# Starting the second panel and the strip split of u inside the first phase, with new semaphore accounting for z

A Trainium2 kernel in raw Bass, reviewed for correctness before it was run.

## The reference

~~~python
import numpy as np
import jax
import jax.numpy as jnp
def _softmax(x, axis=-1):
    return jax.nn.softmax(x, axis=axis)
def _gelu(x):
    return jax.nn.gelu(x, approximate=True)
def _silu(x):
    return jax.nn.silu(x)
def _sigmoid(x):
    return jax.nn.sigmoid(x)
def _layernorm(x, axis=-1, eps=1e-05):
    m = jnp.mean(x, axis=axis, keepdims=True)
    v = jnp.var(x, axis=axis, keepdims=True)
    return (x - m) / jnp.sqrt(v + eps)
def _scatter_add(tgt, idx, src, axis=0):
    return tgt.at[idx].add(src)
def _segment_sum(src, seg, n):
    return jax.ops.segment_sum(src, seg, n)
kernel_name = 'mk_adj_resnorm_d1_adj_r2_fb550d'
def setup_inputs(seed: int=0):
    np.random.seed(seed)
    _w = jnp.asarray
    def _rec_inputs():
        import jax
        import jax.numpy as jnp
        _gk = jax.random.key(seed)
        x = 7.22e-05 + 1 * jax.random.normal(jax.random.fold_in(_gk, 1), (2048, 512), jnp.float32)
        _w = (1.0 + jnp.arange(2048, dtype=jnp.float32)) ** (-0.5)
        _w = _w / _w.mean()
        _pij = jnp.clip(0.000976562 * _w[:, None] * _w[None, :], 0.0, 1.0)
        _a = jax.random.uniform(jax.random.fold_in(_gk, 2), (2048, 2048)) < _pij
        _a = jnp.logical_or(_a, jnp.swapaxes(_a, -1, -2))
        _a = jnp.logical_or(_a, jnp.eye(2048, dtype=bool))
        _af = _a.astype(jnp.float32)
        _d = jnp.maximum(_af.sum(-1), 1.0) ** (-0.5)
        _af = _af * _d[..., :, None] * _d[..., None, :]
        adj = _af
        return (x, adj)
    x, adj = _rec_inputs()
    def _L0_gnn_setup():
        import jax, jax.numpy as jnp
        import numpy as np
        N = 4096
        D = 512
        def adjacent_mat(adj):
            adj = adj + jnp.eye(adj.shape[0], dtype=adj.dtype)
            deg = jnp.sum(adj, axis=1)
            dinv = jnp.where(deg > 0, deg ** (-0.5), 0.0).astype(adj.dtype)
            return dinv[:, None] * adj * dinv[None, :]
        key = jax.random.key(seed)
        k1, k2 = jax.random.split(key)
        x = jax.random.normal(k1, (N, D), dtype=jnp.float32)
        Coefficient2 = 1e-08 * jnp.ones((N, N), dtype=jnp.float32)
        A = jax.random.uniform(k2, (N, N), dtype=jnp.float32)
        return {'x': x, 'Coefficient2': Coefficient2, 'A': A}
    _L0_gnn_all = _L0_gnn_setup()
    _L0_gnn_in = {k: v for k, v in _L0_gnn_all.items() if k in ()}
    del _L0_gnn_all
    return {'x': x, 'adj': adj}
def reference(x, adj):
    import jax
    import jax.numpy as jnp
    def _L0_gnn_ref(x, Coefficient2, A):
        import jax, jax.numpy as jnp
        import numpy as np
        N = 4096
        D = 512
        def adjacent_mat(adj):
            adj = adj + jnp.eye(adj.shape[0], dtype=adj.dtype)
            deg = jnp.sum(adj, axis=1)
            dinv = jnp.where(deg > 0, deg ** (-0.5), 0.0).astype(adj.dtype)
            return dinv[:, None] * adj * dinv[None, :]
        A_c = jax.lax.stop_gradient(A)
        adj = adjacent_mat((A_c + A_c.T) * 0.5)
        y = Coefficient2 @ adj
        y = y @ x
        return y
    x = _layernorm(x + _L0_gnn_ref(x, adj, adj), axis=-1)
    return x
_drawn_inputs = setup_inputs
def setup_inputs(seed=0):
    import zlib
    import numpy as np
    out = dict(_drawn_inputs(seed))
    spreads = {}
    factors = {}
    for name, (base, spread) in spreads.items():
        noise = np.random.default_rng([zlib.crc32(name.encode()), seed]).standard_normal(out[name].shape)
        drawn = base * np.exp(spread * noise) if base else spread * noise
        out[name] = jnp.asarray(drawn.astype(out[name].dtype))
    for name, factor in factors.items():
        out[name] = (out[name] * factor).astype(out[name].dtype)
    return out
~~~

## The kernel before

This version passed the check below.

~~~python
def build(nc, x, adj, out):
    from contextlib import ExitStack
    import concourse.bass as bass
    from concourse import mybir
    F32, F32R, BF16 = mybir.dt.float32, mybir.dt.float32r, mybir.dt.bfloat16
    ALU = mybir.AluOpType
    ACT = mybir.ActivationFunctionType
    AX = mybir.AxisListType
    P = 128
    N, D = x.shape
    NB = N // P
    G = 4
    NR = NB - G
    CB = 4
    NC = NB // CB
    DEPTH = 4
    LOTS = 6
    FIRST_M, CS_AFTER = 1, 1
    LEFT = [3, 3, 3, 3, 4, 4] + [5] * (NB - 6)
    FIRST_SUM, FIRST_HIGH, FIRST_LOW = {0: (0, 1), 1: (3,)}, {0: (0, 1), 1: (2, 3)}, {1: (1,), 2: (2, 3)}
    LATE = 4
    EPS = 1e-5
    TINY = 1e-30
    F = 4
    S = 32
    NS = P // S
    NT = NB // NS
    SPAN = N // NS
    a_rows_strips = adj.rearrange("(m u q) (s c) -> m s q u c", u=NS, q=S, c=SPAN)
    a_cols_strips = adj.rearrange("(s t b) (m c) -> m s b t c", s=NS, b=S, c=P)
    a_rows = adj.rearrange("(b p) n -> b p n", p=P)
    a_cols = adj.rearrange("(k p) (m c) -> m p k c", p=P, c=P)
    x_rows = x.rearrange("(b p) d -> b p d", p=P)
    out_rows = out.rearrange("(b p) d -> b p d", p=P)
    ctx = ExitStack()
    with ctx:
        place = [16640]
        def at(name, shape, dt, offset):
            return nc.alloc_sbuf_tensor_at(name, shape, dt, offset=offset)
        def sb(name, shape, dt):
            size = F
            for n in shape[1:]:
                size *= n
            offset = place[0]
            place[0] += -(-size // 32) * 32
            return at(name, shape, dt, offset), offset
        def sem(name):
            return ctx.enter_context(nc.semaphore(name))
        u_hi, u_hi_at = sb("u_hi", [P, NB, D], F32R)
        u_lo, u_lo_at = sb("u_lo", [P, NB, D], F32R)
        u_raw = at("u_raw", [P, NB, D], F32, u_lo_at)
        UT = NB // 2
        un = at("un", [P, 2, D], F32, u_hi_at + UT * D * F)
        un_lo = at("un_lo", [P, 3, D], F32R, u_hi_at + (UT + 2) * D * F)
        un_hi = at("un_hi", [P, 3, D], F32R, u_hi_at + (UT + 5) * D * F)
        z, z_at = sb("z", [P, 2, NB, D], F32R)
        z_hi, z_lo = z[:, 0], z[:, 1]
        z_hi_at, z_lo_at = z_at, z_at + NB * D * F
        w0_hi = at("w0_hi", [P, LOTS, G, P], F32R, z_hi_at)
        w0_lo = at("w0_lo", [P, LOTS, G, P], F32R, z_lo_at)
        x_slots = [at(f"x_slots{h}", [P, 2, D], F32, where + LOTS * G * P * F) for h, where in
                   enumerate((z_hi_at, z_lo_at))]
        x_in = [x_slots[h][:, n] for h in range(2) for n in range(2)]
        rows_x = at("rows_x", [P, DEPTH - 2, NB, P], F32, z_hi_at + NB // 2 * D * F)
        cols_x = at("cols_x", [P, DEPTH - 2, NB, P], F32, z_lo_at + NB // 2 * D * F)
        w_hi, w_hi_at = sb("w_hi", [P, 2, NB, P], F32R)
        w_lo, w_lo_at = sb("w_lo", [P, 2, NB, P], F32R)
        at_first = at("at_first", [P, NB, P], F32, w_lo_at + NB * P * F)
        junk = at("junk", [P, 2, NB, P], BF16, w_hi_at + NB * P * F)
        rows, _ = sb("rows", [P, 2, NB, P], F32)
        cols, _ = sb("cols", [P, 2, NB, P], F32)
        row_strips = [rows[:, h].rearrange("p b c -> p (b c)").rearrange("p (u c) -> p u c", c=SPAN) for h in range(2)]
        col_acc, col_acc_at = sb("col_acc", [P, NB, P], F32)
        z_raw = at("z_raw", [P, 2, 2, D], F32R, col_acc_at)
        x_res = at("x_res", [P, 2, D], F32, col_acc_at)
        y_out = at("y_out", [P, 2, D], F32, col_acc_at + 2 * D * F)
        ident, _ = sb("ident", [P, P], F32)
        ident2, _ = sb("ident2", [P, P], F32)
        ones, _ = sb("ones", [P, 1], F32)
        mhalf, _ = sb("mhalf", [P, 1], F32)
        row_sum, _ = sb("row_sum", [P, 2, NB], F32)
        deg_part, _ = sb("deg_part", [P, NB], F32)
        deg, _ = sb("deg", [P, NB], F32)
        deg_pos, _ = sb("deg_pos", [P, NB], F32)
        deg_safe, _ = sb("deg_safe", [P, NB], F32)
        deg_pow, _ = sb("deg_pow", [P, NB], F32)
        dinv, _ = sb("dinv", [P, NB], F32)
        dinv_half, _ = sb("dinv_half", [P, NB], F32)
        stats, _ = sb("stats", [P, 2, 6], F32)
        mean_var, _ = sb("mean_var", [P, 2, 2], F32)
        var_eps, _ = sb("var_eps", [P, 2], F32)
        rstd, _ = sb("rstd", [P, 2], F32)
        ps = ctx.enter_context(nc.psum_tensor("ps", [P, 8, CB * P], F32))
        acc0 = [ps[:, m] for m in range(G)]
        tp = [ps[:, n].rearrange("p (b c) -> p b c", c=P) for n in (G, G + 1)]
        csum = ps[:, G + 2]
        acc = [ps[:, G + 3], ps[:, G + 2]]
        s_const = sem("constants_made")
        s_ident = sem("ident_made")
        s_rx = [sem(f"row_and_x_loaded{s}") for s in range(4)]
        s_c = [sem(f"col_part_loaded{s}") for s in range(4)]
        s_r0 = [sem(f"row0_half_loaded{h}") for h in range(2)]
        s_c0 = [sem(f"col0_half_loaded{h}") for h in range(2)]
        s_x0 = sem("x0_loaded")
        s_t0 = sem("g0_transposed")
        s_diag0 = sem("g0_diag_added")
        s_add0 = sem("g0_chunk_added")
        s_hi0 = sem("g0_hi_ready")
        s_lo0 = sem("g0_lo_ready")
        s_hiw = sem("g0_mirror_hi_ready")
        s_rsum = sem("row_summed")
        s_cnext = sem("col_acc_next_made")
        s_cmid = sem("col_acc_near_made")
        s_cacc = sem("col_acc_made")
        s_ones = sem("col_sum_in_psum")
        s_dpart = sem("deg_part_made")
        s_deg = sem("deg_made")
        s_safe = sem("deg_safe_made")
        s_pos = sem("deg_pos_made")
        s_pow = sem("deg_pow_made")
        s_dinv = sem("dinv_made")
        s_dhalf = sem("dinv_half_made")
        s_uh = sem("u_hi_ready")
        s_ul = sem("u_lo_ready")
        s_prod = sem("g0_step_done")
        s_used = sem("g0_u_used")
        s_row = [sem(f"row_loaded{s}") for s in range(2)]
        s_col = [sem(f"col_loaded{s}") for s in range(2)]
        s_row2 = [sem(f"row_loaded_again{s}") for s in range(2)]
        s_xres = [sem(f"xres_loaded{s}") for s in range(2)]
        s_out = [sem(f"out_stored{s}") for s in range(2)]
        s_un = sem("u_made")
        s_ustrip = [sem(f"u_in_strips{s}") for s in range(2)]
        s_uhs = sem("u_strips_hi_ready")
        s_uls = sem("u_strips_lo_ready")
        s_zstrip = [sem(f"z_in_strips{s}") for s in range(2)]
        s_at = sem("at_made")
        s_tr = sem("row0_transposed")
        s_evac = sem("row0_copied")
        s_diag = sem("diag_added")
        s_w = sem("w_summed")
        s_hi = sem("hi_ready")
        s_lo = sem("lo_ready")
        s_mm = sem("panel_done")
        s_zh = sem("z_hi_ready")
        s_zl = sem("z_lo_ready")
        s_res = sem("residual_added")
        s_stat = sem("stats_made")
        s_var = sem("var_made")
        s_veps = sem("var_eps_made")
        s_rstd = sem("rstd_made")
        s_y = sem("y_normalised")
        block = ctx.enter_context(nc.Block())
        def piece(t, k, b0, b1):
            slot, shift = k % DEPTH, 0
            if k >= NB - DEPTH:
                slot, shift = 2 + k % 2, k - DEPTH * ((k - NB + DEPTH) // 2)
            of = ((rows, cols), (rows_x, cols_x))[slot // 2][t]
            return of[:, slot % 2, b0 - shift:b1 - shift, :]
        def chunks_of(k):
            return [(b, min(b + CB, NB)) for b in range(k, NB, CB)]
        def mirrored(k):
            return NR <= k < NB - 1
        def chunk_at(k):
            return sum(len(chunks_of(j)) + mirrored(j) for j in range(k))
        def chunk_end(k):
            return chunk_at(k) + len(chunks_of(k))
        def row_x_count(k):
            return 32 * (k // 4 + (k % 4 > 0))
        def col_count(k):
            return 16 * (k // 4 + (k % 4 > 0))
        def pieces_of(k):
            cs = chunks_of(k)
            if len(cs) == 1:
                return [(k, NB, chunk_end(k))]
            first = (len(cs) + 1) // 2
            return [(k, cs[first - 1][1], chunk_at(k) + first), (cs[first][0], NB, chunk_end(k))]
        def pieces_end(k):
            return sum(len(pieces_of(j)) for j in range(k + 1))
        HALF = NB // 2
        @block.sync
        def _(sp):
            def load_first():
                for h in range(2):
                    sp.dma_start(rows[:, 0, HALF * h:HALF * h + HALF].rearrange("p b c -> p (b c)"),
                                 a_rows[0, :, HALF * h * P:(HALF * h + HALF) * P]).then_inc(s_r0[h], 16)
                for h in range(2):
                    b = max(1, HALF * h)
                    sp.dma_start(piece(1, 0, b, HALF * h + HALF), a_cols[0, :, b:HALF * h + HALF]).then_inc(s_c0[h], 16)
                sp.dma_start(x_in[0], x_rows[0]).then_inc(s_x0, 16)
            def load_step(k):
                if k >= DEPTH:
                    sp.wait_ge(s_t0, chunk_end(k - DEPTH))
                if DEPTH <= k < NB - DEPTH:
                    sp.wait_ge(s_rsum, pieces_end(k - DEPTH))
                    sp.wait_ge(s_cacc, k - DEPTH + 1)
                    sp.wait_ge(s_lo0, k - DEPTH + 1)
                sp.dma_start(piece(0, k, k, NB).rearrange("p b c -> p (b c)"),
                             a_rows[k, :, k * P:N]).then_inc(s_rx[k % 4], 16)
                if k == DEPTH:
                    sp.wait_ge(s_lo, NC)
                if k < NB - 1:
                    sp.dma_start(piece(1, k, k + 1, NB), a_cols[k, :, k + 1:NB]).then_inc(s_c[k % 4], 16)
                if k >= 4:
                    sp.wait_ge(s_ul, k - 3)
                    sp.wait_ge(s_un, k - 3)
                sp.dma_start(x_in[k % 4], x_rows[k]).then_inc(s_rx[k % 4], 16)
            def place_of(k):
                return S * (k // NT), NS * (k % NT)
            def u_to_strips(k):
                part, tile = place_of(k)
                sp.wait_ge(s_un, k + 1)
                for a in range(NS):
                    sp.dma_start(u_raw[part:part + S, tile + a], un[S * a:S * a + S, k % 2]).then_inc(s_ustrip[k % 2], 16)
            def z_to_strips(n, m):
                part, tile = place_of(m)
                sp.wait_ge(s_zl, n + 1)
                for a in range(NS):
                    sp.dma_start(z[part:part + S, :, tile + a].bitcast(F32), z_raw[S * a:S * a + S, n % 2].bitcast(F32)).then_inc(
                        s_zstrip[n % 2], 16)
            def load_row_strips(m, slot, signal):
                for s in range(NS):
                    sp.dma_start(row_strips[slot][S * s:S * s + S], a_rows_strips[m, s]).then_inc(signal, 16)
            def load_col_strips(p):
                for s in range(NS):
                    sp.dma_start(cols[S * s:S * s + S, p % 2], a_cols_strips[p, s]).then_inc(s_col[p % 2], 16)
            def slot_free(k):
                sp.wait_ge(s_t0, chunk_end(k))
                sp.wait_ge(s_rsum, pieces_end(k))
                sp.wait_ge(s_cacc, k + 1)
                sp.wait_ge(s_lo0, k + 1)
            load_first()
            for k in range(1, NB):
                if k >= LATE:
                    u_to_strips(k - LATE)
                load_step(k)
            slot_free(NB - 2 * DEPTH)
            load_row_strips(1, 0, s_row[0])
            u_to_strips(NB - LATE)
            slot_free(NB - 2 * DEPTH + 1)
            load_col_strips(1)
            for k in range(NB - LATE + 1, NB):
                u_to_strips(k)
            load_col_strips(2)
            made = [0] + list(range(NR, NB)) + list(range(1, NR))
            for p in range(1, NR):
                sp.wait_ge(s_at, NC * p)
                if p < NR - 1:
                    load_row_strips(p + 1, 0, s_row[0])
                else:
                    load_row_strips(0, 0, s_row2[0])
                if p < NR - 2:
                    sp.wait_ge(s_lo, NC * p + NC)
                    load_col_strips(p + 2)
                if p == NR - 1:
                    sp.wait_ge(s_w, NC * NR)
                    load_row_strips(1, 1, s_row2[1])
                for n in {1: (0, 1), 2: (2, 3, 4, 5)}.get(p, (p + G - 1,)):
                    z_to_strips(n, made[n])
            z_to_strips(NB - 1, NR - 1)
            sp.wait_ge(s_zstrip[0], 64 * (NB // 2))
            for j in range(2):
                sp.dma_start(x_res[:, j], x_rows[j]).then_inc(s_xres[j], 16)
            def next_panel(q, j):
                sp.wait_ge(s_at, NC * (NR + q))
                load_row_strips(q + 2, j, s_row2[j])
                sp.wait_ge(s_res, q + 1)
                sp.dma_start(x_res[:, j], x_rows[q + 2]).then_inc(s_xres[j], 16)
                store(q, j)
            def store(q, j):
                sp.wait_ge(s_y, q + 1)
                sp.dma_start(out_rows[q], y_out[:, j]).then_inc(s_out[j], 16)
            with sp.Fori(0, NB // 2 - 1) as i:
                for j in range(2):
                    next_panel(2 * i + j, j)
            for j in range(2):
                store(NB - 2 + j, j)
            for j in range(2):
                sp.wait_ge(s_out[j], 16 * (NB // 2))
        @block.gpsimd
        def _(pool):
            nc.gpsimd.memset(ones[:], 1.0).then_inc(s_const, 1)
            nc.gpsimd.memset(ident[:], 0.0).then_inc(s_const, 1)
            nc.gpsimd.memset(ident2[:], 0.0).then_inc(s_const, 1)
            nc.gpsimd.memset(mhalf[:], -0.5).then_inc(s_const, 1)
            nc.gpsimd.memset(col_acc[:], 0.0).then_inc(s_const, 1)
            pool.wait_ge(s_const, 5)
            for t, v in ((ident, 1.0), (ident2, 2.0)):
                nc.gpsimd.affine_select(out=t[:], in_=t[:], compare_op=ALU.not_equal, fill=v, base=0,
                                        pattern=[[-1, P]], channel_multiplier=1).then_inc(s_ident, 1)
            def invert_root(k):
                pool.wait_ge(s_safe, k + 1)
                nc.gpsimd.tensor_tensor(deg_pow[:, k:k + 1], deg_safe[:, k:k + 1], mhalf[:],
                                        ALU.pow).then_inc(s_pow, 1)
                pool.wait_ge(s_pow, k + 1)
                pool.wait_ge(s_pos, k + 1)
                nc.gpsimd.tensor_tensor(dinv[:, k:k + 1], deg_pow[:, k:k + 1], deg_pos[:, k:k + 1],
                                        ALU.mult).then_inc(s_dinv, 1)
            def accumulate(k, b0, b1, chunks, signal):
                pool.wait_ge(s_add0, chunks)
                return nc.gpsimd.tensor_tensor(col_acc[:, b0:b1], col_acc[:, b0:b1], piece(0, k, b0, b1),
                                               ALU.add).then_inc(signal, 1)
            for k in range(NB):
                n = chunk_at(k)
                b = k + 2
                if k < NB - 1:
                    if k >= 1:
                        pool.wait_ge(s_cacc, k)
                    accumulate(k, k + 1, b, n + 1, s_cnext)
                if len(chunks_of(k)) > 2:
                    b = k + 2 * CB
                    accumulate(k, k + 2, b, n + 2, s_cmid)
                invert_root(k)
                if b < NB:
                    accumulate(k, b, NB, chunk_end(k), s_cacc)
            def u_low_strips(t):
                pool.wait_ge(s_uhs, t + 1)
                nc.gpsimd.tensor_tensor(u_lo[:, t], u_raw[:, t], u_hi[:, t], ALU.subtract).then_inc(s_uls, 1)
            def add_identity(p):
                s, tile = p // NT, NS * (p % NT)
                pool.wait_ge(s_col[p % 2], 64 * ((p + 1) // 2))
                for a in range(NS):
                    diag = cols[:, p % 2, tile + a, S * a:S * a + S]
                    last = nc.gpsimd.tensor_tensor(diag, diag, ident2[:, S * s:S * s + S], ALU.add)
                last.then_inc(s_diag, 1)
            add_identity(1)
            for t in range(UT):
                u_low_strips(t)
            add_identity(2)
            for t in range(UT, NB):
                u_low_strips(t)
            for p in range(3, NR):
                add_identity(p)
            def rstd_of(q, j):
                pool.wait_ge(s_veps, q + 1)
                nc.gpsimd.tensor_tensor(rstd[:, j:j + 1], var_eps[:, j:j + 1], mhalf[:], ALU.pow).then_inc(s_rstd, 1)
            with pool.Fori(0, NB // 2) as i:
                for j in range(2):
                    rstd_of(2 * i + j, j)
        @block.tensor
        def _(pe):
            def passes(out_, hi, lo, mov_hi, mov_lo, first, last):
                nc.tensor.matmul(out_, hi, mov_hi, start=first, stop=False)
                nc.tensor.matmul(out_, hi, mov_lo, start=False, stop=False)
                return nc.tensor.matmul(out_, lo, mov_hi, start=False, stop=last)
            def transposes(bank, src, s):
                for b in range(src.shape[1]):
                    last = nc.tensor.transpose(tp[bank][:, b], src[:, b], ident[:])
                last.then_inc(s, 1)
            def transpose_chunk(k, n, b0, b1):
                if n < 2:
                    pe.wait_ge(s_evac, n + NC - 1)
                else:
                    pe.wait_ge(s_add0, n - 1)
                if k == 0:
                    pe.wait_ge(s_c0[(b1 - 1) // HALF], 16)
                elif b0 == k:
                    pe.wait_ge(s_rx[k % 4], row_x_count(k))
                    if k < NB - 1:
                        pe.wait_ge(s_c[k % 4], col_count(k))
                for b in range(b0, b1):
                    src = piece(0 if b == k else 1, k, b, b + 1)[:, 0]
                    last = nc.tensor.transpose(tp[n % 2][:, b - b0], src, ident[:])
                last.then_inc(s_t0, 1)
            def mirror_step(k):
                n = chunk_end(k)
                pe.wait_ge(s_add0, n)
                transposes(n % 2, piece(0, k, k + 1, NB), s_t0)
            def col_sums(k):
                pe.wait_ge(s_cnext, k)
                pe.wait_ge(s_deg, k)
                nc.tensor.matmul(csum[:, k:k + 1], col_acc[:, k], ones[:], start=True, stop=True).then_inc(s_ones, 1)
            def multiply0(k, m):
                if m == 0:
                    pe.wait_ge(s_ul, k + 1)
                    pe.wait_ge(s_lo0, k + 1)
                    if k > NR:
                        pe.wait_ge(s_add0, chunk_end(k - 1) + 1)
                if m < G:
                    last = passes(acc0[m], w0_hi[:, k % LOTS, m], w0_lo[:, k % LOTS, m], un_hi[:, k % 3], un_lo[:, k % 3],
                                  k == 0, k == NB - 1)
                    if m == G - 1:
                        last.then_inc(s_prod, 1)
                else:
                    pe.wait_ge(s_lo, k // CB + 1)
                    last = passes(acc[0], w_hi[:, 0, k], w_lo[:, 0, k], un_hi[:, k % 3], un_lo[:, k % 3],
                                  k == 0, k == NB - 1)
                    last.then_inc(s_mm if k == NB - 1 else s_used, 1)
            pe.wait_ge(s_ident, 2)
            for c in range(NC):
                pe.wait_ge(s_r0[CB * c // HALF], 16)
                if c >= 2:
                    pe.wait_ge(s_evac, c - 1)
                transposes(c % 2, rows[:, 0, CB * c:CB * c + CB], s_tr)
            left_over = []
            for k in range(NB):
                if k >= 1 and mirrored(k - 1):
                    mirror_step(k - 1)
                for n, (b0, b1) in enumerate(chunks_of(k)):
                    if n >= FIRST_M and left_over:
                        multiply0(*left_over.pop(0))
                    transpose_chunk(k, chunk_at(k) + n, b0, b1)
                    if k >= 1 and n == min(CS_AFTER, len(chunks_of(k)) - 1):
                        col_sums(k)
                if k >= 1:
                    left_over += [(k - 1, m) for m in range(G + 1)]
                while len(left_over) > LEFT[k]:
                    multiply0(*left_over.pop(0))
            for k, m in left_over:
                multiply0(k, m)
            for m in range(G + 1):
                multiply0(NB - 1, m)
            def multiply(g, j, mov_hi, mov_lo, tile_ready=lambda t: None):
                for t in range(NB):
                    if t % CB == 0:
                        pe.wait_ge(s_lo, NC * g + t // CB + 1)
                    tile_ready(t)
                    last = passes(acc[j], w_hi[:, j, t], w_lo[:, j, t], mov_hi[:, t], mov_lo[:, t],
                                  t == 0, t == NB - 1)
                last.then_inc(s_mm, 1)
            multiply(1, 1, u_hi, u_lo, lambda t: pe.wait_ge(s_uls, t + 1))
            with pe.Fori(0, NR // 2 - 1) as i:
                for j in range(2):
                    p = 2 * i + 2 + j
                    pe.wait_ge(s_zl, G + p - 1)
                    multiply(p, j, u_hi, u_lo)
            def z_ready(t):
                if t % NS == 0:
                    n = NB - NT + t // NS
                    for m in (n, n - 1):
                        pe.wait_ge(s_zstrip[m % 2], 64 * (m // 2 + 1))
            pe.wait_ge(s_zl, NB - 1)
            multiply(NR, 0, z_hi, z_lo, z_ready)
            pe.wait_ge(s_zl, NB)
            multiply(NR + 1, 1, z_hi, z_lo)
            with pe.Fori(1, NB // 2) as i:
                for j in range(2):
                    q = 2 * i + j
                    pe.wait_ge(s_res, q - 1)
                    multiply(NR + q, j, z_hi, z_lo)
        @block.scalar
        def _(act):
            for c in range(NC):
                act.wait_ge(s_tr, c + 1)
                nc.scalar.activation(at_first[:, CB * c:CB * c + CB], tp[c % 2], ACT.Copy).then_inc(s_evac, 1)
            def high_first(c):
                act.wait_ge(s_w, c + 1)
                nc.scalar.activation(w_hi[:, 0, CB * c:CB * c + CB], cols[:, 0, CB * c:CB * c + CB],
                                     ACT.Copy).then_inc(s_hi, 1)
            for k in range(NB):
                if k >= 1 and mirrored(k - 1):
                    j = k - 1
                    act.wait_ge(s_t0, chunk_end(j) + 1)
                    act.wait_ge(s_prod, NB - LOTS)
                    nc.scalar.activation(w0_hi[:, k % LOTS:k % LOTS + NB - k, j - NR], tp[chunk_end(j) % 2][:, 0:NB - k],
                                         ACT.Copy).then_inc(s_hiw, 1)
                if k >= 2:
                    act.wait_ge(s_rsum, pieces_end(k - 2))
                for t, (b0, b1, chunks) in enumerate(pieces_of(k)):
                    if k < NR:
                        act.wait_ge(s_add0, chunks)
                    else:
                        act.wait_ge(s_diag0, k - NR + 1)
                    nc.scalar.activation(junk[:, k % 2, b0:b1], piece(0, k, b0, b1), ACT.Copy,
                                         accum_out=row_sum[:, t, k:k + 1]).then_inc(s_rsum, 1)
                if k >= LOTS:
                    act.wait_ge(s_prod, k - LOTS + 1)
                b = max(k, NR)
                nc.scalar.activation(w0_hi[:, k % LOTS, b - NR:G], piece(0, k, b, NB), ACT.Copy).then_inc(s_hi0, 1)
                if k == 0:
                    act.wait_ge(s_x0, 16)
                act.wait_ge(s_dinv, k + 1)
                if k >= 3:
                    act.wait_ge(s_used, k - 2)
                nc.scalar.activation(un_hi[:, k % 3], x_in[k % 4], ACT.Copy, scale=dinv[:, k:k + 1]).then_inc(s_uh, 1)
                if k >= 2:
                    act.wait_ge(s_ustrip[k % 2], 64 * (k // 2))
                nc.scalar.activation(un[:, k % 2], x_in[k % 4], ACT.Copy, scale=dinv[:, k:k + 1]).then_inc(s_un, 1)
                for c in FIRST_HIGH.get(k, ()):
                    high_first(c)
            def u_high_strips(tiles):
                for t in tiles:
                    nc.scalar.activation(u_hi[:, t], u_raw[:, t], ACT.Copy).then_inc(s_uhs, 1)
            def in_strips(k):
                for n in (k, k - 1):
                    act.wait_ge(s_ustrip[n % 2], 64 * (n // 2 + 1))
            def z_high(n, m, src, j):
                if not isinstance(n, int) or n >= 2:
                    act.wait_ge(s_zstrip[j], 64 * z_round(n))
                nc.scalar.activation(z_raw[:, j, 0], src, ACT.Copy, scale=dinv_half[:, bass.ds(m, 1)]).then_inc(s_zh, 1)
            def z_round(n):
                return n // 2
            def high1(p, j):
                for c in range(NC):
                    act.wait_ge(s_w, NC * p + c + 1)
                    nc.scalar.activation(w_hi[:, j, CB * c:CB * c + CB], cols[:, j, CB * c:CB * c + CB],
                                         ACT.Copy).then_inc(s_hi, 1)
            for group in range(2):
                in_strips(NB - NT + group)
                u_high_strips(range(NS * group, NS * group + NS))
            high1(1, 1)
            act.wait_ge(s_prod, NB)
            act.wait_ge(s_mm, 1)
            in_strips(NB - 1)
            u_high_strips(range(UT, NB))
            act.wait_ge(s_dhalf, 1)
            z_high(0, 0, acc[0], 0)
            z_high(1, NR, acc0[0], 1)
            high1(2, 0)
            for n in range(2, G + 1):
                z_high(n, NR + n - 1, acc0[n - 1], n % 2)
            def z_after(p, i, j):
                act.wait_ge(s_mm, p + 1)
                act.wait_ge(s_zstrip[j], 64 * (i + G // 2))
                nc.scalar.activation(z_raw[:, j, 0], acc[j], ACT.Copy,
                                     scale=dinv_half[:, bass.ds(p, 1)]).then_inc(s_zh, 1)
            z_after(1, 0, 1)
            with act.Fori(1, NR // 2 - 1) as i:
                for j in range(2):
                    p = 2 * i + j
                    act.wait_ge(s_mm, p)
                    high1(p + 1, 1 - j)
                    z_after(p, i, j)
            act.wait_ge(s_mm, NR - 2)
            high1(NR - 1, 1)
            z_after(NR - 2, NR // 2 - 1, 0)
            def high2(q, j):
                act.wait_ge(s_mm, NR + q - 1)
                for c in range(NC):
                    act.wait_ge(s_at, NC * (NR - 1 + q) + c + 1)
                    nc.scalar.activation(w_hi[:, j, CB * c:CB * c + CB], cols[:, j, CB * c:CB * c + CB],
                                         ACT.Copy).then_inc(s_hi, 1)
            high2(0, 0)
            z_after(NR - 1, NR // 2 - 1, 1)
            high2(1, 1)
            with act.Fori(1, NB // 2) as i:
                for j in range(2):
                    high2(2 * i + j, j)
        @block.vector
        def _(dve):
            dve.wait_ge(s_ident, 2)
            def add(out_, a, b, s):
                return nc.vector.tensor_tensor(out_, a, b, ALU.add).then_inc(s, 1)
            def degrees(k):
                two = len(pieces_of(k)) == 2
                made, signal = (deg_part, s_dpart) if two else (deg, s_deg)
                dve.wait_ge(s_rsum, pieces_end(k) - two)
                if k == 0:
                    nc.vector.tensor_scalar(made[:, 0:1], row_sum[:, 0, 0:1], 0.5, None, ALU.mult).then_inc(signal, 1)
                else:
                    dve.wait_ge(s_ones, k)
                    nc.vector.tensor_scalar(made[:, k:k + 1], csum[:, k:k + 1], row_sum[:, 0, k:k + 1], 0.5, ALU.add,
                                            ALU.mult).then_inc(signal, 1)
                if two:
                    dve.wait_ge(s_rsum, pieces_end(k))
                    dve.wait_ge(s_dpart, k + 1)
                    nc.vector.tensor_scalar(deg[:, k:k + 1], row_sum[:, 1, k:k + 1], 0.5, deg_part[:, k:k + 1],
                                            ALU.mult, ALU.add).then_inc(s_deg, 1)
                dve.wait_ge(s_deg, k + 1)
                one = 1.0 if k < NR else 0.0
                nc.vector.tensor_scalar(deg_safe[:, k:k + 1], deg[:, k:k + 1], one, TINY, ALU.add,
                                        ALU.max).then_inc(s_safe, 1)
                nc.vector.tensor_scalar(deg_pos[:, k:k + 1], deg[:, k:k + 1], -one, None, ALU.is_gt).then_inc(s_pos, 1)
            def u_low(k):
                dve.wait_ge(s_uh, k + 1)
                nc.vector.scalar_tensor_tensor(un_lo[:, k % 3], x_in[k % 4], dinv[:, k:k + 1], un_hi[:, k % 3], ALU.mult,
                                               ALU.subtract).then_inc(s_ul, 1)
            def low(g, j, c, src):
                dve.wait_ge(s_hi, NC * g + c + 1)
                nc.vector.tensor_tensor(w_lo[:, j, CB * c:CB * c + CB], src, w_hi[:, j, CB * c:CB * c + CB],
                                        ALU.subtract).then_inc(s_lo, 1)
            def sum_first(c):
                b = CB * c
                if c == 0:
                    dve.wait_ge(s_add0, 1)
                    add(cols[:, 0, 0], rows[:, 0, 0], ident2[:], s_diag)
                    b = 1
                dve.wait_ge(s_evac, c + 1)
                add(cols[:, 0, b:CB * c + CB], at_first[:, b:CB * c + CB], cols[:, 0, b:CB * c + CB], s_w)
            for k in range(NB):
                if k >= 1 and mirrored(k - 1):
                    dve.wait_ge(s_hiw, k - NR)
                    nc.vector.tensor_tensor(w0_lo[:, k % LOTS:k % LOTS + NB - k, k - 1 - NR], tp[chunk_end(k - 1) % 2][:, 0:NB - k],
                                            w0_hi[:, k % LOTS:k % LOTS + NB - k, k - 1 - NR], ALU.subtract).then_inc(s_add0, 1)
                if k == 1:
                    dve.wait_ge(s_x0, 16)
                    u_low(0)
                    low(0, 0, 0, cols[:, 0, 0:CB])
                if k >= 1:
                    dve.wait_ge(s_rx[k % 4], row_x_count(k))
                n = chunk_at(k)
                for t, (b0, b1) in enumerate(chunks_of(k)):
                    dve.wait_ge(s_t0, n + 1)
                    w = piece(0, k, b0, b1)
                    add(w, tp[n % 2][:, 0:b1 - b0], w, s_add0)
                    n += 1
                    if k >= 2 and t == min(1, len(chunks_of(k)) - 1):
                        u_low(k - 1)
                if k >= NR:
                    diag = piece(0, k, k, k + 1)[:, 0]
                    dve.wait_ge(s_add0, n)
                    add(diag, diag, ident2[:], s_diag0)
                for c in FIRST_LOW.get(k, ()):
                    low(0, 0, c, cols[:, 0, CB * c:CB * c + CB])
                for c in FIRST_SUM.get(k, ()):
                    sum_first(c)
                degrees(k)
                if k == 0:
                    sum_first(2)
                b = max(k, NR)
                dve.wait_ge(s_hi0, k + 1)
                nc.vector.tensor_tensor(w0_lo[:, k % LOTS, b - NR:G], piece(0, k, b, NB),
                                        w0_hi[:, k % LOTS, b - NR:G], ALU.subtract).then_inc(s_lo0, 1)
            u_low(NB - 1)
            dve.wait_ge(s_dinv, NB)
            nc.vector.tensor_scalar(dinv_half[:], dinv[:], 0.5, None, ALU.mult).then_inc(s_dhalf, 1)
            def transpose_chunk(c, source, target):
                nc.vector.transpose(target[:, CB * c:CB * c + CB].rearrange("p t (u q) -> p u t q", q=S),
                                    source[:, :, P * c:P * c + P].rearrange("p u (t q) -> p u t q", q=S)
                                    ).then_inc(s_at, 1)
            def panel1(p, j):
                def sum_chunk(c):
                    dve.wait_ge(s_at, NC * (p - 1) + c + 1)
                    add(cols[:, j, CB * c:CB * c + CB], rows[:, 1, CB * c:CB * c + CB],
                        cols[:, j, CB * c:CB * c + CB], s_w)
                dve.wait_ge(s_row[0], 64 * p)
                dve.wait_ge(s_w, NC * p)
                transpose_chunk(0, row_strips[0], rows[:, 1])
                transpose_chunk(1, row_strips[0], rows[:, 1])
                dve.wait_ge(s_diag, p + 1)
                sum_chunk(0)
                transpose_chunk(2, row_strips[0], rows[:, 1])
                sum_chunk(1)
                low(p, j, 0, cols[:, j, 0:CB])
                transpose_chunk(3, row_strips[0], rows[:, 1])
                for c in range(2, NC):
                    sum_chunk(c)
                    low(p, j, c - 1, cols[:, j, CB * (c - 1):CB * c])
                low(p, j, NC - 1, cols[:, j, CB * (NC - 1):NB])
            def z_low(n, m, src, j):
                dve.wait_ge(s_zh, n + 1)
                nc.vector.scalar_tensor_tensor(z_raw[:, j, 1], src, dinv_half[:, bass.ds(m, 1)], z_raw[:, j, 0],
                                               ALU.mult, ALU.subtract).then_inc(s_zl, 1)
            dve.wait_ge(s_col[1], 64)
            panel1(1, 1)
            z_low(0, 0, acc[0], 0)
            z_low(1, NR, acc0[0], 1)
            panel1(2, 0)
            for n in range(2, G + 1):
                z_low(n, NR + n - 1, acc0[n - 1], n % 2)
            z_low(G + 1, 1, acc[1], 1)
            with dve.Fori(1, NR // 2 - 1) as i:
                for j in range(2):
                    p = 2 * i + j
                    panel1(p + 1, 1 - j)
                    z_low(G + p, p, acc[j], j)
            panel1(NR - 1, 1)
            z_low(NB - 2, NR - 2, acc[0], 0)
            def panel2(q, i, j):
                def low_chunk(c):
                    low(NR + q, j, c, cols[:, j, CB * c:CB * c + CB])
                dve.wait_ge(s_row2[j], 64 * i + 64)
                dve.wait_ge(s_lo, NC * (NR + q - 1))
                transpose_chunk(0, row_strips[j], cols[:, j])
                for c in range(1, NC):
                    transpose_chunk(c, row_strips[j], cols[:, j])
                    low_chunk(c - 1)
                low_chunk(NC - 1)
            def finish(q, i, j, again):
                dve.wait_ge(s_xres[j], 16 * i + 16)
                if again:
                    dve.wait_ge(s_out[j], 16 * i)
                dve.wait_ge(s_mm, NR + q + 1)
                add(y_out[:, j], acc[j], x_res[:, j], s_res)
                dve.wait_ge(s_res, q + 1)
                nc.vector.bn_stats(stats[:, j], y_out[:, j]).then_inc(s_stat, 1)
                dve.wait_ge(s_ident, 2)
                dve.wait_ge(s_stat, q + 1)
                nc.vector.bn_aggr(mean_var[:, j], stats[:, j]).then_inc(s_var, 1)
                dve.wait_ge(s_var, q + 1)
                nc.vector.tensor_scalar(var_eps[:, j:j + 1], mean_var[:, j, 1:2], EPS, None, ALU.add).then_inc(s_veps, 1)
                dve.wait_ge(s_rstd, q + 1)
                nc.vector.tensor_scalar(y_out[:, j], y_out[:, j], mean_var[:, j, 0:1], rstd[:, j:j + 1],
                                        ALU.subtract, ALU.mult).then_inc(s_y, 1)
            panel2(0, 0, 0)
            z_low(NB - 1, NR - 1, acc[1], 1)
            panel2(1, 0, 1)
            finish(0, 0, 0, False)
            panel2(2, 1, 0)
            finish(1, 0, 1, False)
            with dve.Fori(1, NB // 2 - 1) as i:
                for j in range(2):
                    q = 2 * i + j
                    panel2(q + 1, i + j, 1 - j)
                    finish(q, i, j, True)
            panel2(NB - 1, NB // 2 - 1, 1)
            finish(NB - 2, NB // 2 - 1, 0, True)
            finish(NB - 1, NB // 2 - 1, 1, True)
def kernel(x, adj):
    import numpy as np
    import concourse.bacc as bacc
    from concourse import mybir
    from concourse.bass_utils import run_bass_kernel_spmd
    nc = bacc.Bacc("TRN2", target_bir_lowering=False, num_devices=1)
    arrays = {"x": np.ascontiguousarray(x), "adj": np.ascontiguousarray(adj)}
    aps = [nc.dram_tensor(n, a.shape, mybir.dt.float32, kind="ExternalInput").ap() for n, a in arrays.items()]
    out = nc.dram_tensor("out", arrays["x"].shape, mybir.dt.float32, kind="ExternalOutput").ap()
    build(nc, *aps, out)
    return run_bass_kernel_spmd(nc, [arrays], core_ids=[0]).results[0]["out"]
~~~

## The change

The change fills the tail of the first phase. Panel 1's transposes, sums and first split chunk run in VectorE's steps 13 to 15, and ScalarE and GpSimd start the high/low split of u in strip layout as soon as each tile's strips have landed. Tiles of `u_hi` that share bytes with `un`, `un_lo` and `un_hi` are written in the order of `U_ORDER`, each after the last user of its bytes, and TensorE multiplies panel 1 in that same order. The z blocks of the last four rows get their own semaphore `s_zlast`, so that panel 2 waits only for the accumulator bank it reuses.

~~~diff
--- before.py
+++ after.py
@@ -17,8 +17,11 @@
     LOTS = 6
     FIRST_M, CS_AFTER = 1, 1
     LEFT = [3, 3, 3, 3, 4, 4] + [5] * (NB - 6)
     FIRST_SUM, FIRST_HIGH, FIRST_LOW = {0: (0, 1), 1: (3,)}, {0: (0, 1), 1: (2, 3)}, {1: (1,), 2: (2, 3)}
+    U_ORDER = [0, 1, 2, 3, 4, 5, 6, 7, 8, 9, 11, 12, 14, 15, 10, 13]
+    U_HIGH = {(14, 0): 2, (14, 1): 2, (15, 0): 2}
+    U_EARLY = 2
     LATE = 4
     EPS = 1e-5
     TINY = 1e-30
     F = 4
@@ -143,8 +146,9 @@
         s_lo = sem("lo_ready")
         s_mm = sem("panel_done")
         s_zh = sem("z_hi_ready")
         s_zl = sem("z_lo_ready")
+        s_zlast = sem("z_lo_of_last_ready")
         s_res = sem("residual_added")
         s_stat = sem("stats_made")
         s_var = sem("var_made")
         s_veps = sem("var_eps_made")
@@ -213,9 +217,12 @@
                 for a in range(NS):
                     sp.dma_start(u_raw[part:part + S, tile + a], un[S * a:S * a + S, k % 2]).then_inc(s_ustrip[k % 2], 16)
             def z_to_strips(n, m):
                 part, tile = place_of(m)
-                sp.wait_ge(s_zl, n + 1)
+                if m < NR:
+                    sp.wait_ge(s_zl, m + 1)
+                else:
+                    sp.wait_ge(s_zlast, m - NR + 1)
                 for a in range(NS):
                     sp.dma_start(z[part:part + S, :, tile + a].bitcast(F32), z_raw[S * a:S * a + S, n % 2].bitcast(F32)).then_inc(
                         s_zstrip[n % 2], 16)
             def load_row_strips(m, slot, signal):
@@ -235,20 +242,22 @@
                     u_to_strips(k - LATE)
                 load_step(k)
             slot_free(NB - 2 * DEPTH)
             load_row_strips(1, 0, s_row[0])
-            u_to_strips(NB - LATE)
             slot_free(NB - 2 * DEPTH + 1)
             load_col_strips(1)
-            for k in range(NB - LATE + 1, NB):
+            for k in range(NB - LATE, NB - 1):
                 u_to_strips(k)
             load_col_strips(2)
+            sp.wait_ge(s_at, NC)
+            load_row_strips(2, 0, s_row[0])
+            u_to_strips(NB - 1)
             made = [0] + list(range(NR, NB)) + list(range(1, NR))
             for p in range(1, NR):
                 sp.wait_ge(s_at, NC * p)
-                if p < NR - 1:
+                if 1 < p < NR - 1:
                     load_row_strips(p + 1, 0, s_row[0])
-                else:
+                elif p == NR - 1:
                     load_row_strips(0, 0, s_row2[0])
                 if p < NR - 2:
                     sp.wait_ge(s_lo, NC * p + NC)
                     load_col_strips(p + 2)
@@ -299,8 +308,19 @@
             def accumulate(k, b0, b1, chunks, signal):
                 pool.wait_ge(s_add0, chunks)
                 return nc.gpsimd.tensor_tensor(col_acc[:, b0:b1], col_acc[:, b0:b1], piece(0, k, b0, b1),
                                                ALU.add).then_inc(signal, 1)
+            def u_low_strips(n):
+                t = U_ORDER[n]
+                pool.wait_ge(s_uhs, n + 1)
+                nc.gpsimd.tensor_tensor(u_lo[:, t], u_raw[:, t], u_hi[:, t], ALU.subtract).then_inc(s_uls, 1)
+            def add_identity(p):
+                s, tile = p // NT, NS * (p % NT)
+                pool.wait_ge(s_col[p % 2], 64 * ((p + 1) // 2))
+                for a in range(NS):
+                    diag = cols[:, p % 2, tile + a, S * a:S * a + S]
+                    last = nc.gpsimd.tensor_tensor(diag, diag, ident2[:, S * s:S * s + S], ALU.add)
+                last.then_inc(s_diag, 1)
             for k in range(NB):
                 n = chunk_at(k)
                 b = k + 2
                 if k < NB - 1:
@@ -312,24 +332,17 @@
                     accumulate(k, k + 2, b, n + 2, s_cmid)
                 invert_root(k)
                 if b < NB:
                     accumulate(k, b, NB, chunk_end(k), s_cacc)
-            def u_low_strips(t):
-                pool.wait_ge(s_uhs, t + 1)
-                nc.gpsimd.tensor_tensor(u_lo[:, t], u_raw[:, t], u_hi[:, t], ALU.subtract).then_inc(s_uls, 1)
-            def add_identity(p):
-                s, tile = p // NT, NS * (p % NT)
-                pool.wait_ge(s_col[p % 2], 64 * ((p + 1) // 2))
-                for a in range(NS):
-                    diag = cols[:, p % 2, tile + a, S * a:S * a + S]
-                    last = nc.gpsimd.tensor_tensor(diag, diag, ident2[:, S * s:S * s + S], ALU.add)
-                last.then_inc(s_diag, 1)
-            add_identity(1)
-            for t in range(UT):
-                u_low_strips(t)
-            add_identity(2)
-            for t in range(UT, NB):
-                u_low_strips(t)
+                if k == NR:
+                    add_identity(1)
+                if k == NB - 2:
+                    for n in range(U_EARLY):
+                        u_low_strips(n)
+            for n in range(U_EARLY, NB):
+                u_low_strips(n)
+                if n == UT:
+                    add_identity(2)
             for p in range(3, NR):
                 add_identity(p)
             def rstd_of(q, j):
                 pool.wait_ge(s_veps, q + 1)
@@ -409,30 +422,32 @@
             for k, m in left_over:
                 multiply0(k, m)
             for m in range(G + 1):
                 multiply0(NB - 1, m)
-            def multiply(g, j, mov_hi, mov_lo, tile_ready=lambda t: None):
-                for t in range(NB):
-                    if t % CB == 0:
-                        pe.wait_ge(s_lo, NC * g + t // CB + 1)
-                    tile_ready(t)
+            def multiply(g, j, mov_hi, mov_lo, tile_ready=lambda n: None, order=range(NB)):
+                chunks = 0
+                for n, t in enumerate(order):
+                    if t // CB >= chunks:
+                        chunks = t // CB + 1
+                        pe.wait_ge(s_lo, NC * g + chunks)
+                    tile_ready(n)
                     last = passes(acc[j], w_hi[:, j, t], w_lo[:, j, t], mov_hi[:, t], mov_lo[:, t],
-                                  t == 0, t == NB - 1)
+                                  n == 0, n == NB - 1)
                 last.then_inc(s_mm, 1)
-            multiply(1, 1, u_hi, u_lo, lambda t: pe.wait_ge(s_uls, t + 1))
+            multiply(1, 1, u_hi, u_lo, lambda n: pe.wait_ge(s_uls, n + 1), U_ORDER)
             with pe.Fori(0, NR // 2 - 1) as i:
                 for j in range(2):
                     p = 2 * i + 2 + j
-                    pe.wait_ge(s_zl, G + p - 1)
+                    pe.wait_ge(s_zl, p - 1)
                     multiply(p, j, u_hi, u_lo)
             def z_ready(t):
                 if t % NS == 0:
                     n = NB - NT + t // NS
                     for m in (n, n - 1):
                         pe.wait_ge(s_zstrip[m % 2], 64 * (m // 2 + 1))
-            pe.wait_ge(s_zl, NB - 1)
+            pe.wait_ge(s_zl, NR - 1)
             multiply(NR, 0, z_hi, z_lo, z_ready)
-            pe.wait_ge(s_zl, NB)
+            pe.wait_ge(s_zl, NR)
             multiply(NR + 1, 1, z_hi, z_lo)
             with pe.Fori(1, NB // 2) as i:
                 for j in range(2):
                     q = 2 * i + j
@@ -446,8 +461,31 @@
             def high_first(c):
                 act.wait_ge(s_w, c + 1)
                 nc.scalar.activation(w_hi[:, 0, CB * c:CB * c + CB], cols[:, 0, CB * c:CB * c + CB],
                                      ACT.Copy).then_inc(s_hi, 1)
+            u_tiles = iter(U_ORDER)
+            def u_high_strips(count):
+                for _ in range(count):
+                    t = next(u_tiles)
+                    k = NB - NT + t // NS
+                    for n in (k, k - 1):
+                        act.wait_ge(s_ustrip[n % 2], 64 * (n // 2 + 1))
+                    if t >= UT:
+                        act.wait_ge(s_ustrip[1], 64 * (NB // 2))
+                        last = {11: 14, 14: 14, 12: 15, 15: 15, 10: NB, 13: NB}.get(t)
+                        if last == NB:
+                            act.wait_ge(s_prod, NB)
+                            act.wait_ge(s_mm, 1)
+                        elif last:
+                            act.wait_ge(s_used, last)
+                    nc.scalar.activation(u_hi[:, t], u_raw[:, t], ACT.Copy).then_inc(s_uhs, 1)
+            def high1_chunk(p, j, c):
+                act.wait_ge(s_w, NC * p + c + 1)
+                nc.scalar.activation(w_hi[:, j, CB * c:CB * c + CB], cols[:, j, CB * c:CB * c + CB],
+                                     ACT.Copy).then_inc(s_hi, 1)
+            def high1(p, j):
+                for c in range(NC):
+                    high1_chunk(p, j, c)
             for k in range(NB):
                 if k >= 1 and mirrored(k - 1):
                     j = k - 1
                     act.wait_ge(s_t0, chunk_end(j) + 1)
@@ -466,8 +504,11 @@
                 if k >= LOTS:
                     act.wait_ge(s_prod, k - LOTS + 1)
                 b = max(k, NR)
                 nc.scalar.activation(w0_hi[:, k % LOTS, b - NR:G], piece(0, k, b, NB), ACT.Copy).then_inc(s_hi0, 1)
+                u_high_strips(U_HIGH.get((k, 0), 0))
+                if k == NB - 1:
+                    high1_chunk(1, 1, 0)
                 if k == 0:
                     act.wait_ge(s_x0, 16)
                 act.wait_ge(s_dinv, k + 1)
                 if k >= 3:
@@ -475,35 +516,25 @@
                 nc.scalar.activation(un_hi[:, k % 3], x_in[k % 4], ACT.Copy, scale=dinv[:, k:k + 1]).then_inc(s_uh, 1)
                 if k >= 2:
                     act.wait_ge(s_ustrip[k % 2], 64 * (k // 2))
                 nc.scalar.activation(un[:, k % 2], x_in[k % 4], ACT.Copy, scale=dinv[:, k:k + 1]).then_inc(s_un, 1)
+                u_high_strips(U_HIGH.get((k, 1), 0))
                 for c in FIRST_HIGH.get(k, ()):
                     high_first(c)
-            def u_high_strips(tiles):
-                for t in tiles:
-                    nc.scalar.activation(u_hi[:, t], u_raw[:, t], ACT.Copy).then_inc(s_uhs, 1)
-            def in_strips(k):
-                for n in (k, k - 1):
-                    act.wait_ge(s_ustrip[n % 2], 64 * (n // 2 + 1))
             def z_high(n, m, src, j):
                 if not isinstance(n, int) or n >= 2:
                     act.wait_ge(s_zstrip[j], 64 * z_round(n))
                 nc.scalar.activation(z_raw[:, j, 0], src, ACT.Copy, scale=dinv_half[:, bass.ds(m, 1)]).then_inc(s_zh, 1)
             def z_round(n):
                 return n // 2
-            def high1(p, j):
-                for c in range(NC):
-                    act.wait_ge(s_w, NC * p + c + 1)
-                    nc.scalar.activation(w_hi[:, j, CB * c:CB * c + CB], cols[:, j, CB * c:CB * c + CB],
-                                         ACT.Copy).then_inc(s_hi, 1)
-            for group in range(2):
-                in_strips(NB - NT + group)
-                u_high_strips(range(NS * group, NS * group + NS))
-            high1(1, 1)
+            u_high_strips(2)
+            high1_chunk(1, 1, 1)
+            u_high_strips(2)
+            high1_chunk(1, 1, 2)
+            high1_chunk(1, 1, 3)
+            u_high_strips(NB - 10)
             act.wait_ge(s_prod, NB)
             act.wait_ge(s_mm, 1)
-            in_strips(NB - 1)
-            u_high_strips(range(UT, NB))
             act.wait_ge(s_dhalf, 1)
             z_high(0, 0, acc[0], 0)
             z_high(1, NR, acc0[0], 1)
             high1(2, 0)
@@ -568,16 +599,48 @@
             def low(g, j, c, src):
                 dve.wait_ge(s_hi, NC * g + c + 1)
                 nc.vector.tensor_tensor(w_lo[:, j, CB * c:CB * c + CB], src, w_hi[:, j, CB * c:CB * c + CB],
                                         ALU.subtract).then_inc(s_lo, 1)
+            def transpose_chunk(c, source, target):
+                nc.vector.transpose(target[:, CB * c:CB * c + CB].rearrange("p t (u q) -> p u t q", q=S),
+                                    source[:, :, P * c:P * c + P].rearrange("p u (t q) -> p u t q", q=S)
+                                    ).then_inc(s_at, 1)
+            def panel1(p, j):
+                def sum_chunk(c):
+                    dve.wait_ge(s_at, NC * (p - 1) + c + 1)
+                    add(cols[:, j, CB * c:CB * c + CB], rows[:, 1, CB * c:CB * c + CB],
+                        cols[:, j, CB * c:CB * c + CB], s_w)
+                def low_chunk(c):
+                    low(p, j, c, cols[:, j, CB * c:CB * c + CB])
+                dve.wait_ge(s_row[0], 64 * p)
+                dve.wait_ge(s_w, NC * p)
+                transpose_chunk(0, row_strips[0], rows[:, 1])
+                transpose_chunk(1, row_strips[0], rows[:, 1])
+                yield
+                dve.wait_ge(s_diag, p + 1)
+                sum_chunk(0)
+                transpose_chunk(2, row_strips[0], rows[:, 1])
+                sum_chunk(1)
+                yield
+                transpose_chunk(3, row_strips[0], rows[:, 1])
+                sum_chunk(2)
+                low_chunk(0)
+                sum_chunk(3)
+                yield
+                for c in range(1, NC):
+                    low_chunk(c)
+            def whole(pieces):
+                for _ in pieces:
+                    pass
             def sum_first(c):
                 b = CB * c
                 if c == 0:
                     dve.wait_ge(s_add0, 1)
                     add(cols[:, 0, 0], rows[:, 0, 0], ident2[:], s_diag)
                     b = 1
                 dve.wait_ge(s_evac, c + 1)
                 add(cols[:, 0, b:CB * c + CB], at_first[:, b:CB * c + CB], cols[:, 0, b:CB * c + CB], s_w)
+            first_pieces = panel1(1, 1)
             for k in range(NB):
                 if k >= 1 and mirrored(k - 1):
                     dve.wait_ge(s_hiw, k - NR)
                     nc.vector.tensor_tensor(w0_lo[:, k % LOTS:k % LOTS + NB - k, k - 1 - NR], tp[chunk_end(k - 1) % 2][:, 0:NB - k],
@@ -610,52 +673,32 @@
                 b = max(k, NR)
                 dve.wait_ge(s_hi0, k + 1)
                 nc.vector.tensor_tensor(w0_lo[:, k % LOTS, b - NR:G], piece(0, k, b, NB),
                                         w0_hi[:, k % LOTS, b - NR:G], ALU.subtract).then_inc(s_lo0, 1)
+                if k > NR:
+                    if k == NR + 1:
+                        dve.wait_ge(s_col[1], 64)
+                    next(first_pieces)
             u_low(NB - 1)
             dve.wait_ge(s_dinv, NB)
             nc.vector.tensor_scalar(dinv_half[:], dinv[:], 0.5, None, ALU.mult).then_inc(s_dhalf, 1)
-            def transpose_chunk(c, source, target):
-                nc.vector.transpose(target[:, CB * c:CB * c + CB].rearrange("p t (u q) -> p u t q", q=S),
-                                    source[:, :, P * c:P * c + P].rearrange("p u (t q) -> p u t q", q=S)
-                                    ).then_inc(s_at, 1)
-            def panel1(p, j):
-                def sum_chunk(c):
-                    dve.wait_ge(s_at, NC * (p - 1) + c + 1)
-                    add(cols[:, j, CB * c:CB * c + CB], rows[:, 1, CB * c:CB * c + CB],
-                        cols[:, j, CB * c:CB * c + CB], s_w)
-                dve.wait_ge(s_row[0], 64 * p)
-                dve.wait_ge(s_w, NC * p)
-                transpose_chunk(0, row_strips[0], rows[:, 1])
-                transpose_chunk(1, row_strips[0], rows[:, 1])
-                dve.wait_ge(s_diag, p + 1)
-                sum_chunk(0)
-                transpose_chunk(2, row_strips[0], rows[:, 1])
-                sum_chunk(1)
-                low(p, j, 0, cols[:, j, 0:CB])
-                transpose_chunk(3, row_strips[0], rows[:, 1])
-                for c in range(2, NC):
-                    sum_chunk(c)
-                    low(p, j, c - 1, cols[:, j, CB * (c - 1):CB * c])
-                low(p, j, NC - 1, cols[:, j, CB * (NC - 1):NB])
-            def z_low(n, m, src, j):
+            def z_low(n, m, src, j, signal=s_zl):
                 dve.wait_ge(s_zh, n + 1)
                 nc.vector.scalar_tensor_tensor(z_raw[:, j, 1], src, dinv_half[:, bass.ds(m, 1)], z_raw[:, j, 0],
-                                               ALU.mult, ALU.subtract).then_inc(s_zl, 1)
-            dve.wait_ge(s_col[1], 64)
-            panel1(1, 1)
+                                               ALU.mult, ALU.subtract).then_inc(signal, 1)
+            whole(first_pieces)
             z_low(0, 0, acc[0], 0)
-            z_low(1, NR, acc0[0], 1)
-            panel1(2, 0)
+            z_low(1, NR, acc0[0], 1, s_zlast)
+            whole(panel1(2, 0))
             for n in range(2, G + 1):
-                z_low(n, NR + n - 1, acc0[n - 1], n % 2)
+                z_low(n, NR + n - 1, acc0[n - 1], n % 2, s_zlast)
             z_low(G + 1, 1, acc[1], 1)
             with dve.Fori(1, NR // 2 - 1) as i:
                 for j in range(2):
                     p = 2 * i + j
-                    panel1(p + 1, 1 - j)
+                    whole(panel1(p + 1, 1 - j))
                     z_low(G + p, p, acc[j], j)
-            panel1(NR - 1, 1)
+            whole(panel1(NR - 1, 1))
             z_low(NB - 2, NR - 2, acc[0], 0)
             def panel2(q, i, j):
                 def low_chunk(c):
                     low(NR + q, j, c, cols[:, j, CB * c:CB * c + CB])
~~~

## The check

The check is the build for the chip, then a run in the instruction-level simulator with its race detector on. The run must end, and the outputs must be finite and agree with the reference within bounds. The ways it can end:

A. it passes
B. a data race: two accesses to the same memory (SBUF, PSUM or DRAM) that nothing orders, a PSUM bank conflict among them
C. a semaphore race: a wait that different increments can meet, or an increment or clear that is not ordered with a wait and can change what the wait sees
D. deadlock or hang: instructions wait on each other for ever, whether the build finds the cycle, the simulator stops, or the run times out
E. NaN or inf turns up in an output or on the way
F. wrong values: finite, but they differ from the reference by more than the check allows
G. a read of memory that was never written or still holds another tile's data, or an access out of bounds
H. the build refuses the kernel: no space, an operand or instruction that the hardware rules do not allow, or a check of the builder such as low-precision accumulation
I. the chip stops the program with an error

## The review, before the run

Constants: NB=16, NR=12, NC=4, UT=8, DEPTH=4, LATE=4.

**`u_hi` tiles over live buffers (least trust).** `un` is tiles 8–9, `un_lo` 10–12 and `un_hi` 13–15.
- Slots go by k%3, so k=13 uses tiles 11 and 14, k=14 uses 12 and 15, and k=15 uses 10 and 13. The table `{11: 14, 14: 14, 12: 15, 15: 15, 10: NB, 13: NB}` matches.
- `s_used` rises once per k on the last matmul of `multiply0(k, G)`. So 14 covers k=0..13, and 15, the most it reaches, covers k=14. For k=15 the code waits `s_prod` 16 and `s_mm` 1.
- VectorE's reads of `un_hi` are covered because TensorE waited on `s_ul`.
- Tiles 8 and 9 wait for `s_ustrip[0]` and `s_ustrip[1]` at 512, so the DMAs of k=14 and 15 have read `un`.

**Strip data.** Tile t needs rows k with k%4 = t//4, the last being 12+t//4. Tiles 0–3 wait `s_ustrip[0]`≥448 and tiles 4–7 wait `s_ustrip[1]`≥448. Before `un` is rewritten ScalarE waits for the earlier copies of that parity, so two copies cannot mix their counts. GpSimd's in-place `u_lo` write follows `s_uhs`, counted in the same order.

**`junk` under `w_hi[:, 1]`.** Slot 0 covers tiles 0–7 and slot 1 tiles 8–15.
- Chunk 0 overlaps only k≤6 and chunk 2 only k≤7; both are covered by ScalarE's own `s_rsum` wait.
- Chunk 1 overlaps k=14. It waits `s_w`≥6, made after `degrees(14)`, which waited for that row sum.
- Chunk 3 overlaps k=15. It waits `s_w`≥8, made after `degrees(15)`.

**`at_first` under `w_lo[:, 1]`.** `panel1` waits `s_w`≥4, so all readers are done.

**Early panel 1.** `rows[:, 0]`, `rows[:, 1]` and `cols[:, 1]` last hold k=8 and k=9, since later k use `rows_x` and `cols_x`. SP passes `slot_free(9)` before `load_col_strips(1)`, and VectorE waits `s_col[1]`≥64 at k=13 before transposing into `rows[:, 1]`. `s_diag`≥2 is VectorE's increment at k=0 plus GpSimd's `add_identity(1)`.

**Cycles.**
- SP reaches `load_col_strips(1)` needing `s_ul` and `s_un` at 12 only. So GpSimd waiting at the end of its k=12 and VectorE at the end of its k=13 are both released.
- SP's new `sp.wait_ge(s_at, NC)` needs the fourth transpose in VectorE's k=15. That needs nothing from `u_to_strips(15)`.
- `low_chunk(0)` needs `s_hi`≥5. ScalarE gives it at k=15 before waiting for `s_dinv`, and its own `s_w`≥5 came from VectorE's k=14.
- GpSimd's two early tiles follow `invert_root(14)`. ScalarE makes them before it needs `s_dinv`≥15.
- `add_identity(2)` comes after tile 8, whose `u_hi` write waits for `u_to_strips(15)`, which follows `s_at`≥4. No cycle.

**Row loads.** Row 2 is loaded once before the loop, and `1 < p < NR - 1` loads 3..11. `s_row[0]` reaches 64p as `panel1` expects.

**z counts.** `s_zl` becomes m+1 for m=0..11, and `s_zlast` becomes 1..4 for m=12..15. `z_to_strips` uses exactly these. TensorE's `s_zl`≥p−1 means that panel p−2 has left `acc[j]`; 11 and 12 before panels NR and NR+1 are likewise right. The looser wait at p=2 is safe because `acc0` uses banks 0–3, while `acc` uses 7 and 6.

**`csum` and `acc[1]` share bank 6.** `multiply(1, 1, ...)` waits `s_lo`≥5, which follows `degrees(15)` on VectorE.

**Order and shapes.** `U_ORDER` is a permutation. ScalarE consumes 2+2+2+2+2+6=16 tiles. The chunk waits in `multiply` rise 1, 2, 3, 4 and cover tiles 11 and 10. `start` and `stop` follow n. The generator yields three times, and `whole` finishes chunks 1–3. Only the summation order changes numerically. SBUF allocation is unchanged and one semaphore is added.

A 89%, B 4%, C 1%, D 3%, E 0.5%, F 1%, G 0.5%, H 0.5%, I 0.5%.

Forecast: A

## The result

The version passed the check.

## Which parts matter

Each of these was run through the same check:

- the change without its part at lines 316 to 425 (from `def u_low_strips(t):`) of the kernel before: deadlocked ("DeadlockException: Deadlock detected! / simulate(): machine quiescent with 9 timeline(s) still parked — deadlock: /   core 0 I-1414: parked on SemWait { wait: SyncWait { sync_type: semaphore, id: 134, ant_name: Some("u_lo_ready"), wait_mode: sem_ge_imm, wait_value: Some(15), wait_reg: None }, receive_overhead_ns: 12 }")

## Why

The version passed, and the left-out run, read with the code order, points to one ordering the overlap depends on.

**Where `add_identity(1)` stands.** With NR=12 and NB=16, `if k > NR:` resumes `first_pieces` in VectorE's trips 13, 14 and 15. The second resume, at the end of trip 14, begins with `dve.wait_ge(s_diag, p + 1)`, which is `s_diag` ≥ 2. VectorE gives the first increment in `sum_first(0)`, and GpSimd gives the second in `add_identity(1)`. The changed code issues that under `if k == NR:`, so GpSimd does it in trip 12.

Without the change at lines 316 to 425, the call returns to its old place after GpSimd's whole k loop.
- VectorE (waiter): end of trip 14, on `s_diag`, before `degrees(15)`.
- GpSimd (holder): `add_identity(1)` follows `invert_root(15)`, which waits `s_safe` ≥ 16.
- `s_safe` reaches 16 only in `degrees(15)`, which VectorE has not reached.

That closes a cycle. The printed wait, `u_lo_ready` at 15, fits a victim of it. TensorE's `multiply0(14, 0)` waits `s_ul` ≥ 15, and `u_low(14)` stands in VectorE's trip 15. The report prints only this one of nine parked timelines, so the VectorE and GpSimd ends come from code order.

**What else that part held.** It also carried the new `multiply` order and `pe.wait_ge(s_zl, p - 1)`. With the old `G + p - 1`, TensorE at p=2 would want `s_zl` ≥ 5. `s_zl` now counts only m < NR, so it would stand at 2 after `z_low(G + 1, 1, ...)`, and the later ones need later panels. That would hang too, but the printed wait is earlier. Neither slip was run alone.

**The wait for column strips.** GpSimd in trip 12 waits for `load_col_strips(1)`. SP issues that after `load_step(15)`, which asks for `s_ul` and `s_un` at 12 only, and after `slot_free(9)`. None of these needs GpSimd past trip 12.

**`u_hi` over `un`, `un_lo` and `un_hi`.** The last users by k % 3 are k=13 in tiles 11 and 14, k=14 in tiles 12 and 15, and k=15 in tiles 10 and 13. The waits `s_used` ≥ 14, `s_used` ≥ 15, and `s_prod` ≥ 16 with `s_mm` ≥ 1 cover them. Tiles 8 and 9 wait for both strip counts at 512, when the DMAs have read `un`. An entry one too small for tile 11, 12 or 10 could let ScalarE overwrite an operand TensorE still reads: a race (not run). Tiles 14, 15 and 13 come later in `U_ORDER`, so ScalarE has already made those waits.

**One order for three engines.** ScalarE, GpSimd and TensorE all follow `U_ORDER`, so `s_uhs` and `s_uls` ≥ n + 1 cover the n-th entry. `start` and `stop` follow n. Natural order on one engine could read a tile not yet made (not run).

**The z counts.** `s_zl` is m + 1 for m = 0..11, and `s_zlast` is 1..4 for m = 12..15, just as `z_to_strips` reads them. TensorE's p − 1 means panel p − 2 has left `acc[j]`. `acc0` is in banks 0 to 3, and `acc` in banks 7 and 6.

**Not settled.** No run isolates the tile table, the `s_zlast` split or the early row load. No timing is shown.

## On a chip

The pass does not show that the overlap saves time on a chip. The Trainium skill's SBUF page says that a VectorE instruction with two SBUF inputs and a GpSimd instruction that reads SBUF contend for a shared port under an exclusive lock, and the change places GpSimd's `u_low_strips` beside VectorE's last steps. That is a question of speed; nothing shown points to wrong results.

## The review in hindsight

The forecast of A was right. What decided it was following the engines' program orders under "Cycles". There the review noted that SP reaches `load_col_strips(1)` needing only counts of 12, which releases GpSimd at the end of its trip 12, and it had counted `s_diag` ≥ 2 as VectorE's increment plus `add_identity(1)`.

One counterfactual was not drawn, and the forecast did not need it. The review never set the `s_diag` wait in VectorE's trip 14 beside `invert_root(15)`, the line that would make a cycle if `add_identity(1)` came after the loop. The left-out run, read with the code order, points to this placement, though that run also left out other parts. The review called the `u_hi` tiles the place of least trust. Its counts there agree with the code, but no run tests them apart.

## What to carry to other kernels

When work moves from after a loop into its last trips, list each semaphore the moved work waits on and find its producer on the other engine. The producer must stand before any wait on that other engine which needs a later trip of the consumer. In a deadlock report, place the printed waiter in code order first: here the printed wait on `u_lo_ready` fits a victim, with the cycle between two other engines.
